# A change to a kernel

A Trainium2 kernel in raw Bass. Each change is traced through the code before it is run; then its result is given, and at the end why.

## The inputs

From the reference program:

~~~python
kernel_name = 'mk_recurrent_d1_jaxref_r8_442af5'
~~~

The reference program's inputs, by name, type and shape:

~~~text
L0_attn_x: float32 [2, 1024, 512]
L0_attn_Wq: float32 [512, 512]
L0_attn_Wkv: float32 [512, 256]
L0_attn_Wo: float32 [512, 512]
L0_attn_bo: float32 [512]
L0_ffn_gate_w: float32 [1376, 512]
L0_ffn_up_w: float32 [1376, 512]
L0_ffn_down_w: float32 [512, 1376]
L0_ffn_gate_a: float32 [16, 512]
L0_ffn_gate_b: float32 [1376, 16]
L0_ffn_up_a: float32 [16, 512]
L0_ffn_up_b: float32 [1376, 16]
L0_ffn_down_a: float32 [16, 1376]
L0_ffn_down_b: float32 [512, 16]
~~~

## The kernel

This version passes the check below. Parts that the changes do not touch are left out, as marked.

~~~python
# ... lines 1 to 4 stand in the diff
F32R = mybir.dt.float32r
BF16 = mybir.dt.bfloat16
ACT = mybir.ActivationFunctionType
ALU = mybir.AluOpType
AX = mybir.AxisListType
P = 128
C = 512
LOWEST = -3.0e38
DMA = 16
B, T, D, F, R = 2, 1024, 512, 1376, 16
H, G = 32, 8
HD, REP = D // H, H // G
TOK = B * T
KT = D // P
NCH, TT = TOK // C, C // P
NT = TOK // P
NH = -(-F // P)
rows = [min(P, F - P * h) for h in range(NH)]
FULL = F // P
NBLK = H * HD // P + 1
N = B * G
QT = T // P
# ... lines 27 to 32 stand in the diff
    [(0, 512, 1024, 0)], [(1, 512, 1024, 0)], [(2, 512, 1024, 0)], [(3, 512, 1024, 0)], [(4, 512, 1024, 0)],
    [(5, 640, 1024, 0), (7, 896, 1024, 384)], [(6, 768, 1024, 0)],
]
NJ = len(JOBS)
JOB_COLS = [max(col + q1 - q0 for _, q0, q1, col in job) for job in JOBS]
# ... lines 38 to 41 left out
SLOTS = NJ * REP
# ... lines 43 to 49 left out
S_BANKS, ST_BANKS = 3, 2
STREAM = []
# ... lines 52 to 70 left out
AFTER = [(1, 1), (0, 2), (1, 2), (0, 3), (1, 3)] + [(c, blk) for c in (2, 3) for blk in range(NBLK - 1)]
PROJECTED = []
# ... lines 73 to 78 stand in the diff
        yield "turn", 0, k
    for c in range(NCH):
        yield "proj", c, KEYS_BLOCK
        yield "value", c, 0
        if c + 1 < NCH:
# ... lines 84 to 90 left out
    for i in range(2):
        yield "fold", 0, i
    for h in range(NH):
        for c in range(NCH):
            yield "gate", h, c
            yield "up", h, c
# ... lines 97 to 103 stand in the diff
        yield "down", t, 0
        if 1 <= t <= NT // 2:
            yield "out", t - 1, 0
        elif t >= NT // 2 + 2:
            yield "out", t - 2, 0
    for t in range(NT - 2, NT):
# ... lines 110 to 115 stand in the diff
TAIL = LAST_SLOTS + STEPS["down"] * (NT // 2 - 1) + STEPS["out"] * NT // 2
MIDDLE = TOTAL - LEAD - EARLY - TAIL
# ... lines 118 to 121 left out
    for slot, _ in enumerate(attention):
# ... lines 123 to 130 left out
    for _ in background:
# ... lines 132 to 139 left out
    for kind, n in STREAM:
# ... lines 141 to 154 left out
def layer(nc, x, Wq, Wkv, Wo, bo, gate_w, up_w, down_w, gate_a, gate_b, up_a, up_b, down_a, down_b, out):
# ... lines 156 to 160 left out
    with ExitStack() as ctx:
        def sbuf(stack, name, shape, dt=F32):
            return stack.enter_context(nc.sbuf_tensor(name, shape, dt))
        def low_in_place(stack, name, shape):
            with ExitStack() as brief:
                whole = sbuf(brief, name, shape)
            return whole, sbuf(stack, name + "_lo", shape, F32R)
        def sem(name):
            return ctx.enter_context(nc.semaphore(name))
# ... lines 170 to 174 left out
        ident = sbuf(ctx, "ident", [P, P])
        mask = sbuf(ctx, "mask", [P, C])
        junk = sbuf(ctx, "junk", [P, S_BANKS, C], BF16)
        part = sbuf(ctx, "part_max", [P, REP, QT, 2])
        neg = sbuf(ctx, "neg_max", [P, REP, QT])
        neg_pad = sbuf(ctx, "neg_pad", [P, 2, P])
        neg_parts = neg_pad[:, :, 0:REP * QT].rearrange("p a (h j t) -> p a h j t", h=REP, j=2)
        neg_rows = sbuf(ctx, "neg_rows", [REP * QT, 2, P])
# ... lines 183 to 215 stand in the diff
            dl = sbuf(second, "down_lo", [P, NH, D], F32R)
            woh = sbuf(second, "wo_hi", [P, KT, D], F32R)
# ... lines 218 to 224 stand in the diff
            rr = sbuf(second, "inv_sums", [P, 3, KT, P])
            ch = sbuf(second, "ctx_hi", [P, 3, KT, P], F32R)
            r1 = sbuf(second, "r1", [P, D])
            xt = sbuf(second, "x_again", [P, 3, D])
        def psum(name):
            return ctx.enter_context(nc.psum_tensor(name, [P, C], F32))
# ... lines 231 to 243 left out
        wk_hi = sem("wk_hi_done")
        wk_lo = sem("wk_lo_done")
        wq_hi = sem("wq_hi")
        wq_lo = sem("wq_lo")
        x_landed = [sem(f"x_landed{i}") for i in range(2)]
        x0_landed = [sem(f"x0_landed{t}") for t in range(TT)]
# ... lines 250 to 253 left out
        xT_lo = sem("xT_lo")
        p_hi = sem("p_hi")
# ... lines 256 to 266 stand in the diff
        gated_done = sem("gated_done")
        hid_done = sem("hid_done")
# ... lines 269 to 287 left out
        loaded = [[sem(f"loaded{i}_{pair}") for pair in range(2)] for i in range(2)]
# ... lines 289 to 311 left out
        low_rank = ((gate_w, gate_a, gate_b), (up_w, up_a, up_b))
        def bank_of(key):
            return bank[NUMBER[key] % 2]
        def wait_filled(engine, key):
            engine.wait_ge(filled, NUMBER[key] + 1)
        def projection(c, blk):
# ... lines 318 to 324 stand in the diff
            return slice(64 * (h % 2), 64 * (h % 2) + n)
        block = ctx.enter_context(nc.Block())
        @block.gpsimd
        def _(pool):
            pool.memset(prob[:, 0, 0], 0.0).then_inc(zero_made, 1)
            pool.memset(ident[:, :], 0.0).then_inc(id_made, 1)
# ... lines 331 to 335 left out
            pool.affine_select(out=mask[:, C - P:C], in_=mask[:, C - P:C], compare_op=ALU.is_ge, fill=LOWEST, base=0,
                               pattern=[[-1, P]], channel_multiplier=1).then_inc(mask_made, 1)
            pool.memset(o_sb[0:2, :, :], 1.0).then_inc(const, 1)
            pool.memset(k[:, :, :].bitcast(F32), 0.0).then_inc(const, 1)
            pool.memset(q[:, :, :, :].bitcast(F32), 0.0).then_inc(const, 1)
# ... lines 341 to 346 stand in the diff
                    if 0 <= i < N and h == REP - 1 and DIAGONAL[j]:
                        job = NJ * i + j
# ... lines 349 to 351 left out
                            ins = pool.affine_select(out=blk, in_=blk, compare_op=ALU.is_ge, fill=0.0, base=0,
                                                     pattern=[[0, REP], [1, P]], channel_multiplier=-1)
# ... lines 354 to 360 stand in the diff
                    pool.tensor_tensor(ring[:, t % 8], ring[:, t % 8], xt[:, t % 3], ALU.add).then_inc(r3_done, 1)
                for t in range(NT):
                    yield STEPS["down"]
                    if 1 <= t <= NT // 2:
# ... lines 365 to 374 left out
        def _(sp):
# ... lines 376 to 379 left out
            def store_projection(c, blk):
# ... lines 381 to 385 left out
                if blk < KEYS_BLOCK:
                    dst = s["q"][b, blk * (P // HD):(blk + 1) * (P // HD), 0:ROWS, t0:t0 + C]\
                        .rearrange("h (j e) t -> h j e t", j=3)
                    parts = (hi, hi, lo)
                else:
                    dst = s["k"][:, b, :, :, t0:t0 + C]
                    parts = (hi, lo, hi)
                for j, part_ in enumerate(parts):
                    sp.dma_start(dst[:, j], part_).then_inc(p_stored[n % 2], DMA)
            def store_value(c):
# ... lines 396 to 402 stand in the diff
                if 8 <= n < 2 * NH + 8:
                    wait_filled(sp, ("fold", *divmod(n - 8, 2)))
# ... lines 405 to 423 left out
            def load_hidden(t):
                if t >= 2:
                    wait_filled(sp, ("down", t - 2, 0))
                else:
                    for i in range(3):
                        sp.wait_ge(hid_stored[i], DMA * len(range(i, NH * NCH, 3)))
# ... lines 430 to 433 left out
            def load_out(t):
# ... lines 435 to 438 left out
                else:
                    wait_filled(sp, ("up", NH - 1, NCH - 1))
                if t % QT == 0:
                    for i in range(2):
                        sp.wait_ge(o_stored[i], DMA * (b + 1) * G)
                        sp.wait_ge(r_stored[i], DMA * (b + 1) * G)
                for kb in range(KT):
                    h0 = 8 * kb
                    heads = s["o"][b, a].rearrange("g (h r) n -> (g h) r n", h=REP)
                    sp.dma_start(cr[:, t % 3, kb], heads[h0:h0 + 8, 0:HD, t0:t0 + P]).then_inc(c_landed[t % 3], DMA)
# ... lines 449 to 455 left out
            def background():
                yield KT * STEPS["turn"]
                load_x(2)
                for c in range(NCH):
# ... lines 460 to 463 left out
                    if c + 1 < NCH:
                        yield KT * STEPS["turn"]
                        if c + 3 < NCH:
                            load_x(c + 3)
                        yield STEPS["proj"]
# ... lines 469 to 474 stand in the diff
                for n in range(6):
                    yield STEPS["b_turn"]
                for i in range(2):
                    yield STEPS["fold"]
                    load_more_raw(i)
                for h in range(NH):
                    for c in range(NCH):
                        yield STEPS["gate"]
                        yield STEPS["up"]
                        store_hidden(h, c)
                        if c == 1 and h + 1 < NH:
# ... lines 486 to 499 stand in the diff
                    if h == 1:
                        load_hidden(0)
                        load_hidden(1)
                for t in range(NT):
                    if t == NT // 2 + 1:
# ... lines 505 to 519 left out
            def attention():
                for i, n in rounds():
                    if n == LOAD and i + 1 < N:
                        g = i + 1
                        blk = g % G // 2
                        newest = max(projection(c, part_) for c, part_ in (
# ... lines 526 to 532 stand in the diff
                            sp.wait_ge(st_done, SLOTS * (g - 1))
                        for h in range(2):
# ... lines 535 to 542 left out
                    for p in entries_due(i, n):
                        kind, m = STREAM[p]
# ... lines 545 to 552 left out
                    for a in range(2):
                        g = i - a
                        if 0 <= g < N:
                            if n == STORE_O[a]:
                                sp.wait_ge(o_copied, 2 * g + a + 1)
                                sp.dma_start(s["o"][g // G, a, g % G], o_sb[:, a]).then_inc(o_stored[a], DMA)
# ... lines 559 to 574 left out
            sp.dma_start(wq[:, :, :], Wq.rearrange("(k p) n -> p k n", p=P)).then_inc(wq_landed, DMA)
            sp.wait_ge(zero_made, 1)
            for b in range(B):
                sp.dma_start(s["q"][b, :, ROWS:, :].rearrange("h r (a n) -> h (r a) n", n=C), prob[:, 0, 0])\
                    .then_inc(zero_stored, DMA)
            sp.wait_ge(const, 4)
            for a in range(2):
                for h in range(2):
# ... lines 583 to 593 stand in the diff
        @block.tensor
        def _(pe):
            def take_bank(key):
                u = NUMBER[key]
                if u >= 2:
                    pe.wait_ge(*read_out(*KEYS[u - 2]))
                return bank[u % 2]
            def turn_x(c, kt):
                pe.wait_ge(xn_ready, c + 1)
                out_ = take_bank(("turn", c, kt))
                for t in range(TT):
                    mm = pe.transpose(out_[:, t * P:(t + 1) * P], x_in[:, c % 2, t, kt * P:(kt + 1) * P], ident[:, :])
                mm.then_inc(filled, 1)
                yield STEPS["turn"]
            def project(c, blk):
                pe.wait_ge(xT_lo, KT * (c + 1))
                if blk < KEYS_BLOCK:
                    pe.wait_ge(wq_lo, 1)
                else:
                    pe.wait_ge(wk_lo, 1)
                out_ = take_bank(("proj", c, blk))
                for kt in range(KT):
# ... lines 616 to 619 left out
                    mm = matmul_hi_lo(pe, out_[:, :], lh, ll, xh[:, c, kt], xl[:, c, kt], kt == 0, kt == KT - 1)
                    if kt == KT - 1:
                        mm.then_inc(filled, 1)
                    yield 1
            def value(c):
                out_ = take_bank(("value", c, 0))
                for t in range(TT):
                    for kt in range(KT):
                        mm = pe.matmul(out_[:, t * P:(t + 1) * P], xT[:, kt, t * P:(t + 1) * P],
                                       wkv[:, kt, :, 1], start=kt == 0, stop=kt == KT - 1)
                    if t == TT - 1:
                        mm.then_inc(filled, 1)
# ... lines 632 to 656 stand in the diff
                              is_transpose=True, start=kt == 0, stop=False, skip_group_check=True)
                yield 1
                for kt in range(KT):
                    mm = pe.matmul(out_[:, kt * P:kt * P + hp], a_gu[:, i, kt * P:(kt + 1) * P],
                                   bT[:, i, h * P:h * P + hp], start=False, stop=kt == KT - 1, skip_group_check=True)
                mm.then_inc(filled, 1)
                yield 1
            def hidden(h, c, i):
                hp = rows[h]
                key = ("up" if i else "gate", h, c)
                if c == 0:
                    pe.wait_ge(w_lo, 2 * h + i + 1)
                out_ = take_bank(key)
                for kt in range(KT):
                    mm = matmul_hi_lo(pe, out_[0:hp, :], wh[:, h % 2, i, kt, 0:hp], wl[:, h % 2, i, kt, 0:hp],
                                      xh[:, c, kt], xl[:, c, kt], kt == 0, kt == KT - 1)
                    if kt == KT - 1:
                        mm.then_inc(filled, 1)
                    yield 1
            def fold_down(h):
# ... lines 677 to 690 stand in the diff
                pe.wait_ge(d_lo, NH)
                pe.wait_ge(hl_done, t + 1)
                out_ = take_bank(("down", t, 0))
                for h in range(NH):
                    hp = rows[h]
                    mm = matmul_hi_lo(pe, out_[:, :], hh[0:hp, t % 2, h], hl[0:hp, t % 2, h], dh[0:hp, h], dl[0:hp, h],
                                      h == 0, h == NH - 1)
                    if h == NH - 1:
                        mm.then_inc(filled, 1)
                    yield 1
            def output(t):
                pe.wait_ge(wo_lo, 1)
                pe.wait_ge(cl_done, t + 1)
                out_ = take_bank(("out", t, 0))
                for kb in range(KT):
                    mm = matmul_hi_lo(pe, out_[:, :], ch[:, t % 3, kb], cl[:, t % 3, kb], woh[:, kb], wol[:, kb],
                                      kb == 0, kb == KT - 1)
                    if kb == KT - 1:
                        mm.then_inc(filled, 1)
                    yield 1
            def background():
# ... lines 712 to 727 left out
                for h in range(NH):
                    for c in range(NCH):
                        for i in range(2):
                            yield from hidden(h, c, i)
# ... lines 732 to 738 stand in the diff
                    yield from down(t)
                    if 1 <= t <= NT // 2:
                        yield from output(t - 1)
                    elif t >= NT // 2 + 2:
# ... lines 743 to 745 left out
            def wait_score_bank(p):
                if p >= S_BANKS:
                    kind, n = STREAM[p - S_BANKS]
                    pe.wait_ge(s_read if kind == "unit" else m_copied, n + 1)
            def score_pair(n):
# ... lines 751 to 759 left out
                for odd in range(2):
                    half = head_rows(odd, HALF_ROWS)
                    pe.matmul(sb_[(p + odd) % S_BANKS][:, 0:wd], q[half, g % 2, h // 2, qt * P:(qt + 1) * P],
                              k[half, g % 2, k0:k0 + wd], start=True, stop=True).then_inc(s_done, 1)
            def turn_max(n):
# ... lines 765 to 767 left out
                pe.transpose(sb_[p % S_BANKS][:, 0:P], neg_pad[:, n % 2], ident[:, :]).then_inc(m_turned, 1)
            def scores_t(i, n):
                j, h = divmod(n, REP)
                at = SLOTS * i + n
                if h == 0 and (j == 0 or HALF[j] > HALF[j - 1]):
                    pe.wait_ge(m_landed[HALF[j]], REP * DMA * (i + 1))
                if at >= ST_BANKS:
                    pe.wait_ge(exp_done, at)
                for kt, q0, q1, col in JOBS[j]:
                    for odd in range(2):
                        half = head_rows(odd, HALF_ROWS)
                        mm = pe.matmul(st[odd][:, col:col + q1 - q0], k[half, i % 2, kt * P:(kt + 1) * P],
# ... lines 780 to 782 left out
            def context(job):
# ... lines 784 to 792 left out
                for kt, q0, q1, col in JOBS[j]:
                    for h in range(REP):
                        mm = pe.matmul(ob[32 * h:32 * h + 2 * HD, q0 % C:q0 % C + q1 - q0],
# ... lines 796 to 798 left out
                mm.then_inc(pv_done, 1)
            def attention():
                for i, n in rounds():
                    if 0 <= i < N and n % 2 == 0:
                        scores_t(i, n)
                    for p in entries_due(i, n):
                        kind, m = STREAM[p]
# ... lines 806 to 817 left out
        def _(act):
            def root(c):
                act.wait_ge(ln, 8 * c + 3)
                nc.scalar.activation(small[:, 1], small[:, 0], ACT.Sqrt).then_inc(std_ready, 1)
            def copy_x(c, kt):
# ... lines 823 to 825 left out
                nc.scalar.activation(xh[:, c, kt], bank_of(key)[:, :], ACT.Copy).then_inc(xT_hi, 1)
            def split_projection(c, blk):
# ... lines 828 to 831 left out
                    act.wait_ge(p_stored[n % 2], 3 * DMA * (n // 2))
                nc.scalar.activation(ph[:, n % 2], bank_of(key)[:, :], ACT.Copy).then_inc(p_hi, 1)
# ... lines 834 to 845 stand in the diff
                    i, piece = divmod(n, 3)
# ... lines 847 to 853 stand in the diff
                wait_filled(act, key)
                if h == 0 and i == 0:
                    act.wait_ge(p_lo, NBLK * NCH)
                nc.scalar.activation(wh[:, h % 2, i, :, 0:hp],
                                     bank_of(key)[:, :].rearrange("p (k h) -> p k h", k=KT)[:, :, 0:hp],
                                     ACT.Copy).then_inc(w_hi, 1)
            def tanh(h, c):
                key = ("gate", h, c)
                hp = rows[h]
                n = NCH * h + c
                wait_filled(act, key)
# ... lines 865 to 871 stand in the diff
            def split_down(h):
                key = ("down_fold", h, 0)
                wait_filled(act, key)
                nc.scalar.activation(dh[0:rows[h], h], bank_of(key)[0:rows[h], :], ACT.Copy).then_inc(d_hi, 1)
            def split_wo():
                act.wait_ge(wo_landed, 2 * DMA)
                nc.scalar.activation(woh[:, :, :], wo[:, :, :], ACT.Copy).then_inc(wo_hi, 1)
            def split_hidden(t):
                act.wait_ge(hin_landed[t % 2], 2 * DMA * (t // 2 + 1))
                if t >= 2:
                    wait_filled(act, ("down", t - 2, 0))
# ... lines 883 to 885 left out
            def tanh_y(t):
# ... lines 887 to 890 left out
                nc.scalar.activation(yt[:, :], bank_of(key)[:, :], ACT.Tanh, scale=0.5).then_inc(yt_done, 1)
            def split_context(t):
# ... lines 893 to 895 left out
                nc.scalar.activation(ch[:, t % 3], cr[:, t % 3], ACT.Copy).then_inc(ch_done, 1)
            def background():
                root(0)
                act.wait_ge(wk_landed, DMA)
                nc.scalar.activation(wkh[:, :, :, :], wkv[:, :, :, 0], ACT.Copy).then_inc(wk_hi, 1)
# ... lines 901 to 905 left out
                nc.scalar.activation(wqh[:, :, :], wq[:, :, :], ACT.Copy).then_inc(wq_hi, 1)
                for c in range(NCH):
# ... lines 908 to 911 left out
                    if c + 1 < NCH:
# ... lines 913 to 917 left out
                        yield STEPS["proj"]
                        split_projection(*BESIDE[c])
                for c, blk in AFTER:
                    yield STEPS["proj"]
# ... lines 922 to 928 stand in the diff
                for h in range(NH):
                    for c in range(NCH):
                        yield STEPS["gate"]
                        tanh(h, c)
                        yield STEPS["up"]
                        if c == 1 and h + 1 < NH:
# ... lines 935 to 942 stand in the diff
                    if h == 7:
                        split_wo()
# ... lines 945 to 960 left out
            def exponential(i, n):
                j, h = divmod(n, REP)
                job, at = NJ * i + j, SLOTS * i + n
                act.wait_ge(st_done, at + 1)
                if h == 0 and job >= 3:
                    act.wait_ge(pv_done, job - 2)
                nc.scalar.activation(prob[:, job % 3, h, 0:JOB_COLS[j]], st[at % ST_BANKS][:, 0:JOB_COLS[j]], ACT.Exp,
                                     scale=float(HD) ** -0.5).then_inc(exp_done, 1)
            def copy_max(n):
# ... lines 970 to 973 left out
                nc.scalar.activation(neg_rows[:, a], sb_[POSITION["turn", n] % S_BANKS][0:REP * QT, 0:P],
                                     ACT.Copy).then_inc(m_copied, 1)
# ... lines 976 to 983 left out
            def attention():
                for i, n in rounds():
                    if 0 <= i < N:
                        exponential(i, n)
                    for p in entries_due(i, n):
                        kind, m = STREAM[p]
# ... lines 990 to 997 left out
        def _(dve):
# ... lines 999 to 1025 left out
            def low_x(c, kt):
                dve.wait_ge(xT_hi, KT * c + kt + 1)
                dve.tensor_tensor(xl[:, c, kt], xT[:, kt], xh[:, c, kt], ALU.subtract).then_inc(xT_lo, 1)
            def low_projection(c, blk):
                key = ("proj", c, blk)
# ... lines 1031 to 1036 stand in the diff
                dve.wait_ge(w_hi, 2 * h + i + 1)
                dve.tensor_tensor(wl[:, h % 2, i, :, 0:hp],
                                  bank_of(key)[:, :].rearrange("p (k h) -> p k h", k=KT)[:, :, 0:hp],
                                  wh[:, h % 2, i, :, 0:hp], ALU.subtract).then_inc(w_lo, 1)
            def gate(h, c):
                key = ("gate", h, c)
                hp = rows[h]
# ... lines 1044 to 1047 left out
                dve.scalar_tensor_tensor(out=gated[0:hp], in0=th[0:hp], scalar=1.0, in1=bank_of(key)[0:hp, :],
                                         op0=ALU.add, op1=ALU.mult).then_inc(gated_done, 1)
            def up(h, c):
                key = ("up", h, c)
                hp = rows[h]
                n = NCH * h + c
                wait_filled(dve, key)
                dve.wait_ge(gated_done, n + 1)
# ... lines 1056 to 1059 left out
            def low_down(h):
                key = ("down_fold", h, 0)
                hp = rows[h]
                dve.wait_ge(d_hi, h + 1)
                dve.tensor_tensor(dl[0:hp, h], bank_of(key)[0:hp, :], dh[0:hp, h], ALU.subtract).then_inc(d_lo, 1)
            def low_wo():
                dve.wait_ge(wo_hi, 1)
                dve.tensor_tensor(wol[:, :, :], wo[:, :, :], woh[:, :, :], ALU.subtract).then_inc(wo_lo, 1)
            def low_hidden(t):
                dve.wait_ge(hh_done, t + 1)
                dve.tensor_tensor(hl[:, t % 2, 0:FULL], hin[:, t % 2, 0:FULL], hh[:, t % 2, 0:FULL], ALU.subtract)
                dve.tensor_tensor(hl[0:rows[-1], t % 2, FULL], hin[0:rows[-1], t % 2, FULL],
                                  hh[0:rows[-1], t % 2, FULL], ALU.subtract).then_inc(hl_done, 1)
# ... lines 1073 to 1082 left out
            def low_context(t):
                dve.wait_ge(ch_done, t + 1)
                dve.tensor_tensor(cl[:, t % 3], cr[:, t % 3], ch[:, t % 3], ALU.subtract).then_inc(cl_done, 1)
            def combine(t):
# ... lines 1087 to 1090 left out
                dve.tensor_tensor(r1[:, :], bank_of(key)[:, :], bias[:, :], ALU.add).then_inc(r1_done, 1)
# ... lines 1092 to 1095 left out
            def background():
                layernorm(0)
                dve.wait_ge(wk_hi, 1)
                dve.tensor_tensor(wkl[:, :, :, :], wkv[:, :, :, 0], wkh[:, :, :, :], ALU.subtract).then_inc(wk_lo, 1)
# ... lines 1100 to 1103 left out
                dve.wait_ge(wq_hi, 1)
                dve.tensor_tensor(wql[:, :, :], wq[:, :, :], wqh[:, :, :], ALU.subtract).then_inc(wq_lo, 1)
                for c in range(NCH):
# ... lines 1107 to 1109 left out
                    if c + 1 < NCH:
# ... lines 1111 to 1115 left out
                        yield STEPS["proj"]
                        low_projection(*BESIDE[c])
                for c, blk in AFTER:
                    yield STEPS["proj"]
# ... lines 1120 to 1125 stand in the diff
                for h in range(NH):
                    for c in range(NCH):
                        yield STEPS["gate"]
                        gate(h, c)
                        yield STEPS["up"]
                        up(h, c)
                        if c == 1 and h + 1 < NH:
# ... lines 1133 to 1139 stand in the diff
                    if h == 7:
                        low_wo()
# ... lines 1142 to 1193 left out
            def attention():
                for i, n in rounds():
                    for p in entries_due(i, n):
                        kind, m = STREAM[p]
# ... lines 1198 to 1224 left out
~~~

## The check

Each version is built for the chip and then run in the instruction-level simulator with its race detector on. The run must end, and the outputs must be finite and agree with the reference within bounds. A version can fail by a data race, a semaphore race, a deadlock, NaN or inf, wrong values, a read of memory that it has not written, or a refusal by the build. The simulator fills memory that was never written with NaN and refuses most reads of bytes that still belong to an earlier tile.

## Change 1, to the kernel above

~~~diff
--- before.py
+++ after.py
@@ -1,4 +1,5 @@
 from contextlib import ExitStack
+from itertools import accumulate
 import concourse.bass as bass
 from concourse import mybir
 F32 = mybir.dt.float32
@@ -27,6 +28,7 @@
 ROWS = 3 * HD
 AUG = ROWS + 2
 HALF_ROWS = P // 2
+BESIDE_ROWS, LR = 32, 96
 BT_COLS = [512, 512, F - 1024]
 JOBS = [
     [(0, 0, 512, 0)], [(1, 128, 512, 0), (3, 384, 512, 384)], [(2, 256, 512, 0)],
@@ -73,6 +75,7 @@
 for _c in range(NCH):
     PROJECTED += [(_c, KEYS_BLOCK)] + BESIDE[_c:_c + 1]
 PROJECTED += AFTER
+DOWN_LOADED, DOWN_SPLIT, DOWN_TURNED = 1, 3, 5
 STEPS = dict(turn=1, proj=KT, value=TT, b_turn=1, fold=2, gate=KT, up=KT, down_fold=2, down=NH, out=KT)
 def bank_order():
     for k in range(KT):
@@ -97,7 +100,8 @@
             if c == 1 and h + 1 < NH:
                 for i in range(2):
                     yield "fold", h + 1, i
-    yield "b_turn", 6, 0
+        if h == DOWN_TURNED:
+            yield "b_turn", 6, 0
     for h in range(NH):
         yield "down_fold", h, 0
     for t in range(NT):
@@ -110,6 +114,7 @@
         yield "out", t, 0
 KEYS = list(bank_order())
 NUMBER = {key: u for u, key in enumerate(KEYS)}
+NUMBER_STEPS = dict(zip(KEYS, accumulate(STEPS[kind] for kind, *_ in KEYS)))
 TOTAL = sum(STEPS[kind] for kind, *_ in NUMBER)
 LEAD = sum(STEPS[kind] for (kind, *_), u in NUMBER.items() if u <= NUMBER["proj", 1, 0])
 EARLY = sum(STEPS[kind] for (kind, *_), u in NUMBER.items() if u <= NUMBER["proj", 0, 2]) - LEAD
@@ -183,33 +188,38 @@
         sums = sbuf(ctx, "sums", [P, 2, C // 32])
         inv = sbuf(ctx, "inv", [P, 2, C // 32])
         ring = sbuf(ctx, "ring", [P, 8, D])
-        a_low = sbuf(ctx, "a_low", [R, F])
+        a_low = sbuf(ctx, "a_low", [LR, F])
         b_low = sbuf(ctx, "b_low", [P, 2, NH, R])
+        a_d = sbuf(ctx, "a_d", [LR, F], F32R)
+        b_d_wide = sbuf(ctx, "b_d_wide", [P, KT, LR])
+        bT_d = sbuf(ctx, "bT_d", [LR, D], F32R)
         with ExitStack() as first:
             xh = sbuf(first, "x_hi", [P, NCH, KT, C], F32R)
             xl = sbuf(first, "x_lo", [P, NCH, KT, C], F32R)
             with ExitStack() as own:
                 xT = sbuf(own, "xT", [P, KT, C])
-                wqh = sbuf(own, "wq_hi", [P, KT, H * HD], F32R)
-                wq, wql = low_in_place(own, "wq", [P, KT, H * HD])
+                vs = sbuf(own, "v_sb", [P, 2, G, TT, HD])
+                stats = sbuf(own, "stats", [P, TT, 6])
+                mv = sbuf(own, "mean_var", [P, TT, 2])
+                small = sbuf(own, "small", [P, 5, TT])
                 wkv = sbuf(own, "wkv", [P, KT, G, 2, HD])
                 wkh = sbuf(own, "wk_hi", [P, KT, G, HD], F32R)
                 wkl = sbuf(own, "wk_lo", [P, KT, G, HD], F32R)
+                wqh = sbuf(own, "wq_hi", [P, KT, H * HD], F32R)
+                wq, wql = low_in_place(own, "wq", [P, KT, H * HD])
                 ph = sbuf(own, "proj_hi", [P, 2, C], F32R)
                 pl = sbuf(own, "proj_lo", [P, 2, C], F32R)
-                vs = sbuf(own, "v_sb", [P, G, TT, HD])
-                stats = sbuf(own, "stats", [P, TT, 6])
-                mv = sbuf(own, "mean_var", [P, TT, 2])
-                small = sbuf(own, "small", [P, 5, TT])
             with ExitStack() as own:
+                b_wide = sbuf(own, "b_wide", [P, 2, NH, LR])
+                bT = sbuf(own, "bT", [LR, 2, F], F32R)
+                a_gu = sbuf(own, "a_gu", [LR, 2, D], F32R)
                 wh = sbuf(own, "w_hi", [P, 2, 2, KT, P], F32R)
                 wl = sbuf(own, "w_lo", [P, 2, 2, KT, P], F32R)
-                bT = sbuf(own, "bT", [R, 2, F])
                 th = sbuf(own, "tanh", [P, C])
                 gated = sbuf(own, "gated", [P, C])
                 hid = sbuf(own, "hid", [P, 3, C])
         x_in = ring[:, :, :].rearrange("p (a t) d -> p a t d", a=2)
-        a_gu = a_low[:, 0:2 * D].rearrange("r (i d) -> r i d", i=2)
+        a_gu_raw = a_low[:, 0:2 * D].rearrange("r (i d) -> r i d", i=2)
         b_d = b_low[:, 0, 0:KT]
         with ExitStack() as second:
             dh = sbuf(second, "down_hi", [P, NH, D], F32R)
@@ -218,7 +228,6 @@
             wo, wol = low_in_place(second, "wo", [P, KT, D])
             bias = sbuf(second, "bias", [P, D])
             yt = sbuf(second, "y_tanh", [P, D])
-            bT_d = sbuf(second, "bT_d", [R, D])
             hin, hl = low_in_place(second, "hid_in", [P, 2, NH, P])
             hh = sbuf(second, "hid_hi", [P, 2, NH, P], F32R)
             cr, cl = low_in_place(second, "ctx", [P, 3, KT, P])
@@ -256,11 +265,17 @@
         p_lo = sem("p_lo")
         p_stored = [sem(f"p_stored{i}") for i in range(2)]
         v_copied = sem("v_copied")
-        v_stored = sem("v_stored")
+        v_stored = [sem(f"v_stored{i}") for i in range(2)]
         low_landed = sem("low_landed")
         low_d_landed = sem("low_d_landed")
         raw_landed = [sem(f"raw_landed{i}") for i in range(8)]
-        bT_copied = sem("bT_copied")
+        a_zeroed = sem("a_zeroed")
+        b_zeroed = sem("b_zeroed")
+        b_widened = sem("b_widened")
+        a_hi = sem("a_hi")
+        a_lo = sem("a_lo")
+        b_hi = sem("b_hi")
+        b_lo = sem("b_lo")
         w_hi = sem("w_hi_done")
         w_lo = sem("w_lo_done")
         th_done = sem("th_done")
@@ -318,7 +333,7 @@
             return PROJECTED.index((c, blk))
         def read_out(kind, a, b):
             return dict(turn=(xT_hi, KT * a + b + 1), proj=(p_lo, (kind == "proj" and projection(a, b)) + 1), value=(v_copied, a + 1),
-                        b_turn=(bT_copied, a + 1), fold=(w_lo, 2 * a + b + 1), gate=(gated_done, NCH * a + b + 1),
+                        b_turn=(b_lo, a + 1), fold=(w_lo, 2 * a + b + 1), gate=(gated_done, NCH * a + b + 1),
                         up=(hid_done, NCH * a + b + 1), down_fold=(d_lo, a + 1), down=(y_done, a + 1),
                         out=(r1_done, a + 1))[kind]
         def head_rows(h, n):
@@ -341,6 +356,8 @@
             pool.memset(v[:, :, :, :, :], 1.0).then_inc(const, 1)
             pool.memset(part[:, :, :, :], LOWEST).then_inc(const, 1)
             pool.memset(neg_pad[:, :, :], 0.0).then_inc(const, 1)
+            pool.memset(a_low[:, :], 0.0).then_inc(a_zeroed, 1)
+            pool.memset(b_d_wide[:, :, :], 0.0).then_inc(b_zeroed, 1)
             def attention():
                 for i, n in rounds():
                     j, h = divmod(n, REP)
@@ -354,7 +371,24 @@
                         ins.then_inc(masked, 1)
                     yield
             def background():
-                yield TOTAL - (STEPS["out"] + STEPS["down"]) * NT
+                yield NUMBER_STEPS["proj", 2, 2]
+                for i in range(2):
+                    pool.wait_ge(v_stored[i], DMA * NCH // 2)
+                pool.wait_ge(v_copied, NCH)
+                pool.wait_ge(xT_lo, KT * NCH)
+                pool.wait_ge(low_landed, 10 * DMA)
+                pool.memset(b_wide[:, :, :, :], 0.0).then_inc(b_zeroed, 1)
+                pool.wait_ge(b_zeroed, 2)
+                for j in range(3):
+                    at = slice(BESIDE_ROWS * j, BESIDE_ROWS * j + R)
+                    pool.tensor_copy(b_wide[:, :, 0:FULL, at], b_low[:, :, 0:FULL]).then_inc(b_widened, 1)
+                    pool.tensor_copy(b_wide[0:rows[-1], :, FULL, at], b_low[0:rows[-1], :, FULL]).then_inc(b_widened, 1)
+                yield NUMBER_STEPS["up", DOWN_SPLIT, NCH - 1] - NUMBER_STEPS["proj", 2, 2]
+                pool.wait_ge(low_d_landed, 4 * DMA)
+                for j in range(3):
+                    at = slice(BESIDE_ROWS * j, BESIDE_ROWS * j + R)
+                    pool.tensor_copy(b_d_wide[:, :, at], b_d).then_inc(b_widened, 1)
+                yield TOTAL - (STEPS["out"] + STEPS["down"]) * NT - NUMBER_STEPS["up", DOWN_SPLIT, NCH - 1]
                 def add(t):
                     pool.wait_ge(c_landed[t % 3], 9 * DMA * (t // 3 + 1))
                     pool.wait_ge(r2_done, t + 1)
@@ -396,7 +430,7 @@
                 b, t0 = divmod(c * C, T)
                 sp.wait_ge(v_copied, c + 1)
                 sp.dma_start(s["v"][:, b].rearrange("g p t e -> p g t e")[:, :, t0 // P:t0 // P + TT],
-                             vs[:, :, :, :]).then_inc(v_stored, DMA)
+                             vs[:, c % 2]).then_inc(v_stored[c % 2], DMA)
             def load_raw(n):
                 if n == 0:
                     wait_filled(sp, ("turn", NCH - 1, KT - 1))
@@ -469,6 +503,13 @@
                         store_projection(*BESIDE[c])
                 for n in range(8):
                     load_raw(n)
+                sp.wait_ge(a_zeroed, 1)
+                for i, (_, a_, b_) in enumerate(low_rank):
+                    for j in range(3):
+                        sp.dma_start(a_gu_raw[BESIDE_ROWS * j:BESIDE_ROWS * j + R, i], a_).then_inc(low_landed, DMA)
+                    sp.dma_start(b_low[:, i, 0:FULL], b_[0:FULL * P].rearrange("(h p) r -> p h r", p=P))\
+                        .then_inc(low_landed, DMA)
+                    sp.dma_start(b_low[0:rows[-1], i, FULL], b_[FULL * P:F]).then_inc(low_landed, DMA)
                 for c, blk in AFTER:
                     yield STEPS["proj"]
                     store_projection(c, blk)
@@ -486,14 +527,17 @@
                             for i in range(2):
                                 yield STEPS["fold"]
                                 load_more_raw(2 * (h + 1) + i)
-                            if h + 2 == NH:
-                                wait_filled(sp, ("fold", NH - 1, 1))
-                                sp.dma_start(a_low[:, :], down_a).then_inc(low_d_landed, DMA)
-                                sp.dma_start(b_d, down_b.rearrange("(k p) r -> p k r", p=P)).then_inc(low_d_landed, DMA)
+                    if h == DOWN_LOADED:
+                        sp.wait_ge(a_lo, 1)
+                        sp.wait_ge(b_widened, 6)
+                        for j in range(3):
+                            sp.dma_start(a_low[BESIDE_ROWS * j:BESIDE_ROWS * j + R, :], down_a).then_inc(low_d_landed, DMA)
+                        sp.dma_start(b_d, down_b.rearrange("(k p) r -> p k r", p=P)).then_inc(low_d_landed, DMA)
+                    if h == DOWN_TURNED:
+                        yield STEPS["b_turn"]
                 wait_filled(sp, ("up", NH - 1, NCH - 1))
                 sp.dma_start(wo[:, :, :], Wo.rearrange("(k p) n -> p k n", p=P)).then_inc(wo_landed, DMA)
                 sp.dma_start(bias[:, :], bo.rearrange("(o n) -> o n", o=1).to_broadcast((P, D))).then_inc(wo_landed, DMA)
-                yield STEPS["b_turn"]
                 for h in range(NH):
                     yield STEPS["down_fold"]
                     load_more_raw(2 * NH + h)
@@ -526,7 +570,8 @@
                             (2 * (g // G), blk), (2 * (g // G) + 1, blk), (2 * (g % 2) + 1, KEYS_BLOCK)))
                         for a in range(2):
                             sp.wait_ge(p_stored[a], 3 * DMA * len(range(a, newest + 1, 2)))
-                        sp.wait_ge(v_stored, DMA * (2 * (g % 2) + 2))
+                        for a in range(2):
+                            sp.wait_ge(v_stored[a], DMA * (g % 2 + 1))
                         if g < 2:
                             sp.wait_ge(zero_stored, DMA * B)
                         else:
@@ -583,11 +628,6 @@
                     r0 = 64 * h + ROWS
                     sp.dma_start(k[r0:r0 + 2, a].bitcast(F32).rearrange("r (a n) -> r a n", a=2), o_sb[0:2, :, :])\
                         .then_inc(ones_put, DMA)
-            for i, (_, a_, b_) in enumerate(low_rank):
-                sp.dma_start(a_gu[:, i], a_).then_inc(low_landed, DMA)
-                sp.dma_start(b_low[:, i, 0:FULL], b_[0:FULL * P].rearrange("(h p) r -> p h r", p=P))\
-                    .then_inc(low_landed, DMA)
-                sp.dma_start(b_low[0:rows[-1], i, FULL], b_[FULL * P:F]).then_inc(low_landed, DMA)
             interleave(attention(), background())
             for i in range(8):
                 sp.wait_ge(out_stored[i], DMA * NT // 8)
@@ -632,25 +672,24 @@
                     yield 1
             def turn_b(n):
                 out_ = take_bank(("b_turn", n, 0))
-                if n == 0:
-                    pe.wait_ge(low_landed, 6 * DMA)
+                pe.wait_ge(b_widened, 6 if n < 6 else 9)
                 if n < 6:
                     i, piece = divmod(n, 3)
                     for h in range(4 * piece, min(NH, 4 * piece + 4)):
                         hp = rows[h]
                         c0 = (h - 4 * piece) * P
-                        mm = pe.transpose(out_[0:R, c0:c0 + hp], b_low[0:hp, i, h], ident[0:hp, 0:hp])
+                        mm = pe.transpose(out_[0:LR, c0:c0 + hp], b_wide[0:hp, i, h], ident[0:hp, 0:hp])
                 else:
-                    pe.wait_ge(low_d_landed, 2 * DMA)
                     for kt in range(KT):
-                        mm = pe.transpose(out_[0:R, kt * P:(kt + 1) * P], b_low[:, 0, kt], ident[:, :])
+                        mm = pe.transpose(out_[0:LR, kt * P:(kt + 1) * P], b_d_wide[:, kt], ident[:, :])
                 mm.then_inc(filled, 1)
                 yield STEPS["b_turn"]
             def fold(h, i):
                 n = 2 * h + i
                 hp = rows[h]
                 pe.wait_ge(raw_landed[n % 8], DMA * (n // 8 + 1))
-                pe.wait_ge(bT_copied, 6)
+                pe.wait_ge(b_lo, 6)
+                pe.wait_ge(a_lo, 1)
                 out_ = take_bank(("fold", h, i))
                 for kt in range(KT):
                     pe.matmul(out_[:, kt * P:kt * P + hp], ring[0:hp, n % 8, kt * P:(kt + 1) * P], ident[0:hp, 0:hp],
@@ -677,14 +716,15 @@
                 n = 2 * NH + h
                 hp = rows[h]
                 pe.wait_ge(raw_landed[n % 8], DMA * (n // 8 + 1))
-                pe.wait_ge(bT_copied, 7)
+                pe.wait_ge(b_lo, 7)
+                pe.wait_ge(a_lo, 2)
                 out_ = take_bank(("down_fold", h, 0))
                 for kt in range(KT):
                     pe.matmul(out_[0:hp, kt * P:(kt + 1) * P],
                               ring[:, n % 8].rearrange("p (k h) -> p k h", k=KT)[:, kt, 0:hp], ident[:, :],
                               is_transpose=True, start=kt == 0, stop=False, skip_group_check=True)
                 yield 1
-                pe.matmul(out_[0:hp, :], a_low[:, h * P:h * P + hp], bT_d[:, :], start=False, stop=True,
+                pe.matmul(out_[0:hp, :], a_d[:, h * P:h * P + hp], bT_d[:, :], start=False, stop=True,
                           skip_group_check=True).then_inc(filled, 1)
                 yield 1
             def down(t):
@@ -732,7 +772,8 @@
                         if c == 1 and h + 1 < NH:
                             for i in range(2):
                                 yield from fold(h + 1, i)
-                yield from turn_b(6)
+                    if h == DOWN_TURNED:
+                        yield from turn_b(6)
                 for h in range(NH):
                     yield from fold_down(h)
                 for t in range(NT):
@@ -834,12 +875,12 @@
             def copy_value(c):
                 key = ("value", c, 0)
                 wait_filled(act, key)
-                if c:
-                    act.wait_ge(v_stored, DMA * c)
-                nc.scalar.activation(vs[:, :, :, :].rearrange("p g t e -> p t g e"),
+                if c >= 2:
+                    act.wait_ge(v_stored[c % 2], DMA)
+                nc.scalar.activation(vs[:, c % 2].rearrange("p g t e -> p t g e"),
                                      bank_of(key)[:, :].rearrange("p (t g e) -> p t g e", t=TT, g=G),
                                      ACT.Copy).then_inc(v_copied, 1)
-            def copy_b(n):
+            def split_b(n):
                 key = ("b_turn", n, 0)
                 wait_filled(act, key)
                 if n < 6:
@@ -847,7 +888,13 @@
                     dst, wd = bT[:, i, 512 * piece:512 * piece + BT_COLS[piece]], BT_COLS[piece]
                 else:
                     dst, wd = bT_d[:, :], D
-                nc.scalar.activation(dst, bank_of(key)[0:R, 0:wd], ACT.Copy).then_inc(bT_copied, 1)
+                nc.scalar.activation(dst, bank_of(key)[0:LR, 0:wd], ACT.Copy).then_inc(b_hi, 1)
+            def split_a():
+                act.wait_ge(low_landed, 10 * DMA)
+                nc.scalar.activation(a_gu[:, :, :], a_gu_raw[:, :, :], ACT.Copy).then_inc(a_hi, 1)
+            def split_a_down():
+                act.wait_ge(low_d_landed, 4 * DMA)
+                nc.scalar.activation(a_d[:, :], a_low[:, :], ACT.Copy).then_inc(a_hi, 1)
             def split_weight(h, i):
                 key = ("fold", h, i)
                 hp = rows[h]
@@ -865,7 +912,8 @@
                 if n == 0:
                     for i in range(2):
                         act.wait_ge(p_stored[i], 3 * DMA * NBLK * NCH // 2)
-                    act.wait_ge(v_stored, DMA * NCH)
+                    for i in range(2):
+                        act.wait_ge(v_stored[i], DMA * NCH // 2)
                 else:
                     act.wait_ge(gated_done, n)
                 nc.scalar.activation(th[0:hp], bank_of(key)[0:hp, :], ACT.Tanh, scale=0.5).then_inc(th_done, 1)
@@ -922,7 +970,9 @@
                     split_projection(c, blk)
                 for n in range(6):
                     yield STEPS["b_turn"]
-                    copy_b(n)
+                    if n == 0:
+                        split_a()
+                    split_b(n)
                 for i in range(2):
                     yield STEPS["fold"]
                     split_weight(0, i)
@@ -935,8 +985,11 @@
                             for i in range(2):
                                 yield STEPS["fold"]
                                 split_weight(h + 1, i)
-                yield STEPS["b_turn"]
-                copy_b(6)
+                    if h == DOWN_SPLIT:
+                        split_a_down()
+                    if h == DOWN_TURNED:
+                        yield STEPS["b_turn"]
+                        split_b(6)
                 for h in range(NH):
                     yield STEPS["down_fold"]
                     split_down(h)
@@ -1031,6 +1084,24 @@
                 n = projection(c, blk)
                 dve.wait_ge(p_hi, n + 1)
                 dve.tensor_tensor(pl[:, n % 2], bank_of(key)[:, :], ph[:, n % 2], ALU.subtract).then_inc(p_lo, 1)
+            def low_b(n):
+                key = ("b_turn", n, 0)
+                at = slice(2 * BESIDE_ROWS, 3 * BESIDE_ROWS)
+                dve.wait_ge(b_hi, n + 1)
+                if n < 6:
+                    i, piece = divmod(n, 3)
+                    dst, wd = bT[at, i, 512 * piece:512 * piece + BT_COLS[piece]], BT_COLS[piece]
+                else:
+                    dst, wd = bT_d[at, :], D
+                dve.tensor_tensor(dst, bank_of(key)[at, 0:wd], dst, ALU.subtract).then_inc(b_lo, 1)
+            def low_a():
+                at = slice(BESIDE_ROWS, 2 * BESIDE_ROWS)
+                dve.wait_ge(a_hi, 1)
+                dve.tensor_tensor(a_gu[at], a_gu_raw[at], a_gu[at], ALU.subtract).then_inc(a_lo, 1)
+            def low_a_down():
+                at = slice(BESIDE_ROWS, 2 * BESIDE_ROWS)
+                dve.wait_ge(a_hi, 2)
+                dve.tensor_tensor(a_d[at], a_low[at], a_d[at], ALU.subtract).then_inc(a_lo, 1)
             def low_weight(h, i):
                 key = ("fold", h, i)
                 hp = rows[h]
@@ -1120,6 +1191,9 @@
                     low_projection(c, blk)
                 for n in range(6):
                     yield STEPS["b_turn"]
+                    if n == 0:
+                        low_a()
+                    low_b(n)
                 for i in range(2):
                     yield STEPS["fold"]
                     low_weight(0, i)
@@ -1133,7 +1207,11 @@
                             for i in range(2):
                                 yield STEPS["fold"]
                                 low_weight(h + 1, i)
-                yield STEPS["b_turn"]
+                    if h == DOWN_SPLIT:
+                        low_a_down()
+                    if h == DOWN_TURNED:
+                        yield STEPS["b_turn"]
+                        low_b(6)
                 for h in range(NH):
                     yield STEPS["down_fold"]
                     low_down(h)
~~~

### Trace

1. Hunks in order.
- Header and constants: `accumulate`; `BESIDE_ROWS, LR = 32, 96`; `DOWN_LOADED, DOWN_SPLIT, DOWN_TURNED = 1, 3, 5`.
- Bank order: `b_turn 6` moves into the hidden loop at h=5; `NUMBER_STEPS` added.
- SBUF: `a_low` to 96 rows; new `a_d`, `b_d_wide`; `bT_d` moves to `ctx`; first `own` reordered with `vs` doubled; second `own` gains `b_wide`, `a_gu` and a wider `bT`.
- Semaphores: `v_stored` becomes two; `bT_copied` becomes `b_hi`/`b_lo`; `a_zeroed`, `b_zeroed`, `b_widened`, `a_hi`, `a_lo` are new.
- Pool: two memsets at the start; widening copies in its background.
- SP: low-rank loads later, three copies of each A; down loads at h=1.
- PE: `turn_b` over 96 columns; `fold` and `fold_down` contract over 96 rows in F32R.
- ACT and DVE: `split_a`, `split_b`, `low_a`, `low_b` and the down forms.

2. Bank order. After h=5's units, `bank_order`, PE, SP, ACT and DVE all place the `b_turn` step at the level of the h loop, after the c loop. Pool's yields sum as before: the steps through proj(2,2), then the difference to up(3,3), then the remainder. The bank is freed by `(b_lo, a + 1)`; `low_b` waits `b_hi >= n+1`, so ACT's read precedes DVE's and both precede reuse. Closed.

3. Arithmetic. Is each row block paired correctly? `a_low` holds A at rows 0-15, 32-47, 64-79, and zeros from Pool's memset elsewhere. `split_a` rounds all rows; `low_a` replaces rows 32-63 by raw minus high. `split_b` rounds all of `bT`; `low_b` replaces rows 64-95 by the residual. The 96-row product is Ahi·Bhi + Alo·Bhi + Ahi·Blo. Gaps are zero times zero, since `b_wide` and `b_d_wide` are also memset. The last block has 1376-1280 = 96 rows, copied by the `FULL` line. Piece 2 fills 128+128+96 = 352 columns, which is `BT_COLS[2]`. Values agree.

4. Operand legality. `low_b` takes one PSUM and one SBUF input at 64-95; `low_a` takes two SBUF inputs, both starting at partition 32. The Trainium skill's hang rule for two SBUF inputs needs different quadrants, so it does not apply. Pool's operands are all SBUF. The F32R operands are written by ACT or DVE into F32R tensors. The product has 128 or 96 columns in `fold` and 512 in `fold_down`, each within a bank. Transposes put [96, hp] into a [128,512] bank. Legal.

5. Counts. `low_landed`: per i, 3+1+1 = 5 DMAs, so 10·16. `low_d_landed`: 3+1 = 4. `b_widened`: 2·3 = 6, then 3 more gives 9. `b_zeroed`: `b_d_wide` 1, `b_wide` 2; Pool waits 2 before copying, which meets the skill's warning that consecutive Pool instructions do not order the cores. `a_lo` reaches 1 then 2, `b_lo` 7. All match.

6. `v_stored`. Could store c=2 fill a wait of 16 meant for c=0? `copy_value(2)` waits `v_stored[0] >= 16` before `v_copied` lets SP issue store 2. So partial counts cannot mix. Attention formerly needed 2·(g%2)+2 stores; each parity now needs g%2+1, the same chunks. Pool's and tanh's waits of 64//2 = 32 mean two stores each. Closed.

7. Overlay, with offsets after xh and xl. First `own`: xT 0-8192, vs -12288, stats/mv/small -12496, wkv -16608, wkh -18656, wkl -20704, wqh -28896, wq -37088, ph -41184, pl -45280. Second: b_wide 0-8448, bT -19456, a_gu -23552, wh -31744, wl -39936, th -41984, gated -44032, hid -50176.
- b_wide covers xT and 256 bytes of vs. Pool waits both `v_stored`, `v_copied` 4 (value matmuls done) and `xT_lo` 16.
- bT covers vs, statistics, wkv, wkh and part of wkl. `split_b` waits the filled bank, which follows Pool's waits and every projection matmul.
- a_gu covers wkl and wqh. `split_a` waits only `low_landed`; is that enough? ACT has earlier run `split_projection(3, 3)`, the last of `AFTER`, which waits its bank, so projection reads are finished.

8. wl against ph. `low_weight` has no `p_stored` wait; does it overwrite ph while SP stores it? wl for even h is 31744-35840, inside wq. Odd h is 35840-39936 and meets ph from 37088. The first odd one is h=1, issued on DVE after `gate(0, 0)`, whose inputs come from tanh; tanh at n=0 waits both `p_stored` at 480, ten projections each. th, gated and hid come after the same wait. Closed.

9. Second stage, removed `bT_d`. From xh's start: hin 65536, hh 76800, cr 88064, rr 94208, ch 100352, r1 106496, xt 108544-114688. These cover b_wide through hid (109568-115712). `load_hidden(0)` waits every `hid_stored`, so all folds, gates and stores are done for SP's following loads. xt over hid has the dependency the former rr over hid had. Part of `load_out` and its first call are left out; the printed code does not show a gap.

10. Reuse of a_low and b_low. SP at h=1 waits `a_lo >= 1` (after `a_hi`) and `b_widened >= 6`, covering every reader. `split_a_down` at h=3 and Pool after up(3,3) wait 4·16. The removed wait on the last fold is no longer needed, since folds now read a_gu. `fold_down` waits `a_lo` 2 and `b_lo` 7.

11. Deadlock? Pool at proj(2,2) needs `low_landed`; SP issues those before the `AFTER` stores, needing `a_zeroed`, set at Pool's start, turns and what SP's earlier steps wait for. PE's `turn_b(0)` comes after proj(3,3). Pool's second block needs SP's h=1 loads, and PE needs it at h=5. Every dependency points to earlier steps. The interleaver is left out, but no backward edge appears.

12. Space. First stage: 65536+50176 = 115712; second 114688; formerly 116736. `ctx` grows 5504+1536+2048 = 9088, so net +8064. Visible `ctx` now is 40704 bytes. Lines 170-174 are left out; indexing suggests q 16384, k 8192, prob 24576, o_sb 4096 and v about 3072, giving 97024+115712 = 212736 against about 212,800. It fits narrowly, though the hidden shapes are inferred.

13. Forecast. No fault is shown. The riskiest access is odd-h `wl` over `ph`, closed by `act.wait_ge(p_stored[i], ...)` in tanh ahead of `gate(0, 0)`. The remaining doubt is the narrow space total. A pass is expected.

Verdict before the run: it passes the check (chance of passing: 83 in 100).

### Result

The version passed the check. It also gave the right result on a Trainium2 chip.

## Why change 1 passed

A near version failed with a data race:

~~~text
RaceCondition: Single-core race (core 0)
WRITE(w_lo) without proper synchronization with prior op READ(proj_hi) that updates p_stored0 to 464, but this WRITE only waited on p_stored0 >= 432. The prior op is SDMA packets on HWDGE queue of SP (qSPDynamicHW) engines 0,1,2,3,4,5,6,7 (#136 on engine 0).
Prior Instruction I-544 :  SP DMACopy out=[dt.float32@scratch_q_set+2474496:[[51200, 8], [1024, 16], [1, 512]]] in=[dt.float32@proj_hi_set:[[1024, 128], [1, 1], [1, 512]]] queue=qSPDynamicHW mode=Copy oob_is_err=True cce_op=AluOpType.bypass single_packet=False ant_dge_precooked=False  update:S[p_stored0]+=16
[cut]
~~~

From that version to this one (the hunks that bear on the fault; 6 others are left out):

~~~diff
--- before.py
+++ after.py
@@ -199,5 +199,5 @@
             with ExitStack() as own:
                 xT = sbuf(own, "xT", [P, KT, C])
-                vs = sbuf(own, "v_sb", [P, G, TT, HD])
+                vs = sbuf(own, "v_sb", [P, 2, G, TT, HD])
                 stats = sbuf(own, "stats", [P, TT, 6])
                 mv = sbuf(own, "mean_var", [P, TT, 2])
~~~

The easiest place to break was `wl` laid over `ph`. `low_weight` subtracts into `wl` waiting on `w_hi`, and no printed line there waits for the projection stores. Safety for h=0 comes from the layout.

Past `xh` and `xl`, `wl` slot 0 is 31744-35840. With `vs = sbuf(own, "v_sb", [P, 2, G, TT, HD])`, `vs` takes 4096 bytes and `ph` starts at 37088, 1248 bytes beyond that slot. The near version's `vs` took 2048, so `ph` started at 35040. There `wl[:, 0, 1]`, 33792-35840, covered 800 bytes of `ph` slot 0.

The message fits. `split_projection` waits `3 * DMA * (n // 2)`, 432 at n=18. The second store of n=18, again a `hi` part, raises `p_stored0` to 464. The `w_lo` write knew only 432. The pair is likely `low_weight(0, 1)` against that store; the message names the tensors, not the call.

Slot 1, 35840-39936, still meets `ph`, but its first write is h=1, after `gate(0, 0)`. That follows tanh's `act.wait_ge(p_stored[i], 3 * DMA * NBLK * NCH // 2)`, 480. The `th_done` wait in `gate` is left out, so that link is likely.

The rule, shown by the message, is that an overwrite must be ordered after the DMA's read; the offsets come from the code.

The trace in hindsight. The forecast was right. Step 8 decided it: even-h `wl` at 31744-35840 lies "inside wq", and odd-h `wl` meets `ph` only after the wait of 480. The offsets from step 7 recount correctly. Step 13 ranks odd h as riskiest; the near run broke on an overlap that fits h=0, which step 8 closed by offset.

Step 7's "waits its bank" and step 8's link from tanh to gate rest on left-out lines. Steps 9, 11 and 12 mark their gaps: the `load_out` parts, the interleaver and the inferred shapes of q, k, prob, o_sb and v. The pass settles the space doubt and the deadlock doubt for this build, and the printed chip result was right.

To carry over. When a buffer grows or moves ahead of others in a stacked SBUF layout, recompute the byte ranges of the next stage against buffers that DMAs still read, and name for each overlap the wait that covers the last store, slot by slot.
